# A change to a kernel

A Trainium2 kernel in Tile. Each change is traced through the code before it is run; then its result is given, and at the end why.

## The inputs

From the reference program:

~~~python
kernel_name = 'mk_gnn_preln_d1_gnn_r8_ca77dd'
_drawn_inputs = setup_inputs
def setup_inputs(seed: int=0):
    np.random.seed(seed)
    _w = jnp.asarray
    def _rec_inputs():
        import jax
        import jax.numpy as jnp
        _gk = jax.random.key(seed)
        x = -0.000202 + 1 * jax.random.normal(jax.random.fold_in(_gk, 1), (6250, 128), jnp.float32)
        src = jax.random.randint(jax.random.fold_in(_gk, 2), (200000,), 0, 6250, jnp.int32)
        dst = jnp.minimum((6250 * jax.random.uniform(jax.random.fold_in(_gk, 3), (200000,)) ** 2.0).astype(jnp.int32), 49999)
        _o = jnp.argsort(dst, stable=True)
        src = src[_o]
        dst = dst[_o]
        edge_attr_20 = jax.random.uniform(jax.random.fold_in(_gk, 11), (200000, 20), jnp.float32, 0.0, 1)
        edge_weight1 = jax.random.uniform(jax.random.fold_in(_gk, 13), (200000, 1), jnp.float32, 0.0, 1)
        return (x, src, dst, edge_attr_20, edge_weight1)
    x, src, dst, edge_attr_20, edge_weight1 = _rec_inputs()
    def _L0_gnn_setup():
        import jax, jax.numpy as jnp
        import numpy as np
        N_ATOMS = 6250
        N_PAIRS = 200000
        F = 128
        NF = 128
        RBF = 20
        LOG2 = float(np.log(2.0))
        def shifted_softplus(x):
            return jax.nn.softplus(x) - LOG2
        key = jax.random.key(seed)
        ks = jax.random.split(key, 12)
        inv = lambda n: 1.0 / np.sqrt(n)
        return {'atomic_embedding': jax.random.normal(ks[0], (N_ATOMS, F), jnp.float32), 'pair_indices': jax.random.randint(ks[1], (2, N_PAIRS), 0, N_ATOMS, jnp.int32), 'f_ij': jax.random.uniform(ks[2], (N_PAIRS, RBF), jnp.float32), 'f_ij_cutoff': jax.random.uniform(ks[3], (N_PAIRS, 1), jnp.float32), 'W_in': jax.random.normal(ks[4], (F, NF), jnp.float32) * inv(F), 'W_f1': jax.random.normal(ks[5], (RBF, NF), jnp.float32) * inv(RBF), 'b_f1': jnp.zeros((NF,), jnp.float32), 'W_f2': jax.random.normal(ks[6], (NF, NF), jnp.float32) * inv(NF), 'b_f2': jnp.zeros((NF,), jnp.float32), 'W_o1': jax.random.normal(ks[7], (NF, F), jnp.float32) * inv(NF), 'b_o1': jnp.zeros((F,), jnp.float32), 'W_o2': jax.random.normal(ks[8], (F, F), jnp.float32) * inv(F), 'b_o2': jnp.zeros((F,), jnp.float32)}
    _L0_gnn_all = _L0_gnn_setup()
    _L0_gnn_in = {k: v for k, v in _L0_gnn_all.items() if k in ('W_in', 'W_f1', 'b_f1', 'W_f2', 'b_f2', 'W_o1', 'b_o1', 'W_o2', 'b_o2')}
    del _L0_gnn_all
    return {'x': x, 'src': src, 'dst': dst, 'edge_attr_20': edge_attr_20, 'edge_weight1': edge_weight1, 'L0_gnn_W_in': _L0_gnn_in['W_in'], 'L0_gnn_W_f1': _L0_gnn_in['W_f1'], 'L0_gnn_b_f1': _L0_gnn_in['b_f1'], 'L0_gnn_W_f2': _L0_gnn_in['W_f2'], 'L0_gnn_b_f2': _L0_gnn_in['b_f2'], 'L0_gnn_W_o1': _L0_gnn_in['W_o1'], 'L0_gnn_b_o1': _L0_gnn_in['b_o1'], 'L0_gnn_W_o2': _L0_gnn_in['W_o2'], 'L0_gnn_b_o2': _L0_gnn_in['b_o2']}
def setup_inputs(seed=0):
    import zlib
    import numpy as np
    out = dict(_drawn_inputs(seed))
    spreads = {'L0_gnn_b_f1': (0.0, 0.1),
     'L0_gnn_b_f2': (0.0, 0.1),
     'L0_gnn_b_o1': (0.0, 0.1),
     'L0_gnn_b_o2': (0.0, 0.1)}
    factors = {}
    for name, (base, spread) in spreads.items():
        noise = np.random.default_rng([zlib.crc32(name.encode()), seed]).standard_normal(out[name].shape)
        drawn = base * np.exp(spread * noise) if base else spread * noise
        out[name] = jnp.asarray(drawn.astype(out[name].dtype))
    for name, factor in factors.items():
        out[name] = (out[name] * factor).astype(out[name].dtype)
    return out
~~~

## The kernel

This version passes the check below. Parts that the changes do not touch are left out, as marked.

~~~python
from contextlib import ExitStack
import concourse.bass as bass
import concourse.tile as tile
from concourse import mybir
from concourse._compat import with_exitstack
F32 = mybir.dt.float32
BF16 = mybir.dt.bfloat16
I32 = mybir.dt.int32
I16 = mybir.dt.int16
F16 = mybir.dt.float16
AF = mybir.ActivationFunctionType
ALU = mybir.AluOpType
AX = mybir.AxisListType
PSUM = bass.MemoryType.PSUM
DRAM = bass.MemoryType.DRAM
SP = mybir.EngineType.SP
EPS = 1e-5
P = 128
SC = 1024
SEG = 512
GRP = 16
CAP = 32
BCAP = 16
# ... lines 24 to 34 stand in the diff
    "pm": (1, "D2"), "rem1": (2, "DM"), "rem2": (2, "DR"), "ext": (2, "AX"), "p0": (3, "PE2"), "p1": (3, "PE2"),
    "p2": (4, "PE1"), "p3": (4, "PE1"), "o0": (4, "A0"), "o1": (4, "A0"), "o2": (5, "L"), "o3": (5, "A0"), "rg0": (4, "A1"), "rg1": (5, "A1"),
    "over_pe": (1, "PE1"), "over_out": (1, "PE1"), "over_idx": (5, "DM"), "over_dg": (6, "L"), "over_row": (6, "PE2"),
    "over_eq": (1, "D0"), "over_sum": (8, "PE2"), "over_copy": (1, "A0"), "over_ji": (2, "DM"), "over_int": (3, "AX"),
    "so0": (-4, "D2"), "so1": (-2, "D2"), "so2": (-1, "DR"), "evac": (1, "DM"), "unit": (0, "PE2"), "rk_group": (-6, "DR"),
    "rk_local": (-2, "D2"), "rk_count": (-5, "PE2"), "rk_own": (-4, "D0"), "rk_over": (-2, "PE2"), "rk_slot": (-1, "D1"),
    "stat": (-1, "DR"), "rs0": (0, "AX"), "norm": (0, "D2"), "tp": (1, "PE2"), "relu": (2, "AE"), "mm": (2, "PE1"),
    "x1": (3, "L"), "rm": (3, "D0"), "x2": (3, "A2"), "x3": (4, "DR"), "fmax": (3, "D2"), "f1": (0, "A1"),
    "f2": (0, "D2"), "f3": (1, "A2"), "f4": (1, "D2"), "l_eq": (1, "DM"), "l_count": (2, "PE2"), "l_dup": (1, "D0"),
    "l_scan": (1, "D1"), "l_before": (1, "PE2"), "l_index": (1, "D0"), "l_id": (2, "DR"), "l_place": (4, "PE2"),
    "l_take": (1, "D0"), "l_dg": (0, "AE"), "l_same": (1, "D0"), "l_sum": (1, "PE2"), "l_copy": (1, "L"),
    "l_ji": (1, "DM"), "l_int": (4, "L"),
}
UCLASS = 0
LSHIFT = 0
MAGIC = 12582912.0
BIG = 1024
SW = 16
LEARLY = 12
LLAG = 12
LASTLAG = 5
LCAP = 7
LZERO = (9, 11, 13, 41)
PW = 387
MW = 388
PREP_GAP = 15
TAIL_AHEAD = 6
WIN = 21
WSEG = 256
HB = 64
NR = 3 * WIN
NACC = 4
FPARTS = ((0, 3), (3, 2), (5, 1))
CQ = 16
EARLY_N = 256
ZMAX = 59.5
HALF_AT = 64
@with_exitstack
def tile_gnn(ctx: ExitStack, tc: tile.TileContext, x, fB, cT, srcT, srcr, srci, dstr, win_, wf1, wf2, bias, bo1c, wo1,
             wo2, consts, ident, cmap, out, n_edges):
    nc = tc.nc
    N = out.shape[0]
    NP = x.shape[0]
    NB, RB, BE = fB.shape
    EP = NB * BE
    KF = 6 * RB
    K1 = KF + 3
    FE = RB * BE // P
    NSC = EP // SC
    HALF = NSC // 2
    spread = big(NSC)
    NCH = -(-n_edges // P)
    NQ = -(-NCH // 4)
    NPT = NP // P
    groups = node_groups(NP)
    tgroups = [(g * 512, min(4, (NP - g * 512) // P)) for g in range(-(-NP // 512))]
    NG = len(groups)
    caps = base_caps(NP, NSC)
    ACC_R = NP + P
    GN = NP // GRP
    ZR = 10 if ACC_R % 10 == 0 else 1
    ZEARLY = 3
    K1_END, K2_END, K3_END = 0, 16, 100
    Z2, Z3 = range(ZR), range(14, 14 + 3 * ZR, 3)
    mpq = sorted_quads(NQ)
    mpi = {q: n for n, q in enumerate(mpq)}
    rounds = unit_rounds(mpq)
    uslots = unit_slots(rounds)
    units = {i for us in uslots for i in us}
    mbufs = [max(len(qs) + sum(q > qs[-1] and q + 4 <= us[2 * j + 1] for q in mpq) for qs, us in zip(rounds, uslots))
             for j in range(2)]
    splain = [q for q in range(NQ) if q not in mpi]
    plain = {q: n for n, q in enumerate(splain)}
    NS = len(splain)
    SR = -(-NS // 2)
    LB, LE = listed(NS) if spread else (0, 0)
    CE = min(128, EP // P) if spread else EP // P
    CB = min(4 * NS + 64, EP // P) if spread else 0
    lend = splain[LE - 1] if LE else 0
    scat = [0] * (NQ + 60)
# ... lines 115 to 133 left out
    wk = edge.enter_context(tc.tile_pool(name="wk", bufs=2))
    sp_ = edge.enter_context(tc.tile_pool(name="sp", bufs=4))
    ps = edge.enter_context(tc.tile_pool(name="ps", bufs=2, space=PSUM))
# ... lines 137 to 165 left out
    iotw = cp.tile([P, GN // 2 + SLOTS], F16, name="iot")
    iot = iotw[:, GN // 2:]
# ... lines 168 to 246 left out
        hps = ps.tile([P, 4, P], F32, tag="B", name="hps", bufs=4)
# ... lines 248 to 257 left out
        xps = ps.tile([P, 4, P], F32, tag="B", name="xps", bufs=4)
# ... lines 259 to 388 left out
        t = ps.tile([P, 512], F32, tag="B", name="lcnt", bufs=4)
# ... lines 390 to 394 left out
    def l_dup(w, g):
        if g == 0:
            lst["dup", w] = sp_.tile([P, 4 * SW], F32, tag="ldup", name="ldup", bufs=2)
        gg = (LB + SW * w) // 4 + g
        nc.vector.tensor_scalar(lst["dup", w][:, 16 * g:16 * g + 16], lst.pop(("cnt", gg))[:, :16], wgt2, None,
                                op0=ALU.is_ge)
    def l_scan(w):
        n = 4 * wsize[w]
        dup = lst["dup", w][:, :n]
        j = sp_.tile([P, 4 * SW], F32, tag="lj", name="lj", bufs=1)[:, :n]
        nc.vector.tensor_tensor_scan(j, dup, dup, 0.0, op0=ALU.add, op1=ALU.max)
        jd = sp_.tile([P, 4 * SW], BF16, tag="ljd", name="ljd", bufs=1)[:, :n]
        nc.vector.tensor_tensor(jd, j, dup, op=ALU.mult)
        tot = sp_.tile([P, 1], BF16, tag="ltot", name="ltot", bufs=1)
        nc.vector.tensor_copy(tot, j[:, n - 1:])
        lst["j", w], lst["jd", w], lst["tot", w] = j, jd, tot
    def l_before(w):
        t = ps.tile([P, 512], F32, tag="B", name="lpre", bufs=4)
        nc.tensor.matmul(t[:, 0:1], tri, lst.pop(("tot", w)), start=True, stop=True)
        lst["pre", w] = t
    def l_index(w):
        n0 = 4 * (LB + SW * w)
        n = 4 * wsize[w]
        dup, j, pre = lst.pop(("dup", w))[:, :n], lst.pop(("j", w)), lst.pop(("pre", w))[:, 0:1]
        row = sp_.tile([P, 4 * SW], F32, tag="lrow", name="lrow", bufs=1)[:, :n]
        nc.vector.tensor_scalar(row, j, pre, None, op0=ALU.add)
        oh = sp_.tile([P, P + LCAP + 1], BF16, tag="loh", name="loh", bufs=1)
        nc.vector.tensor_scalar(oh[:, :P + LCAP], iotl, pre, None, op0=ALU.is_equal)
        bad = sp_.tile([P, 4 * SW], F32, tag="lbad", name="lbad", bufs=1)[:, :n]
        nc.vector.tensor_scalar(bad, row, float(P), None, op0=ALU.is_gt)
        nc.vector.scalar_tensor_tensor(bad, j, float(LCAP), bad, op0=ALU.is_gt, op1=ALU.max)
        nc.vector.tensor_scalar(row, row, float(l_base(w) - 1), None, op0=ALU.add)
        nc.vector.scalar_tensor_tensor(j, row, trash, bad, op0=ALU.subtract, op1=ALU.mult)
        nc.vector.tensor_tensor(row, row, j, op=ALU.subtract)
        nc.vector.tensor_tensor(row, row, dup, op=ALU.mult)
        ji = sp_.tile([P, 4 * SW], I32, tag="lji", name="lji", bufs=2)[:, :n]
        nc.vector.tensor_tensor(ji, row, srcT_sb[:, n0:n0 + n], op=ALU.max)
        nc.vector.tensor_tensor(dropT[:, n0:n0 + n], bad, dup, op=ALU.mult)
        lst["ji", w], lst["oh", w] = ji, oh
    def l_id(w):
        n0 = 4 * (LB + SW * w)
        jd = lst.pop(("jd", w))
        own = sp_.tile([P, LCAP], F32, tag="lown", name="lown", bufs=1)
        n = 4 * wsize[w]
        t = wk.tile([P, 4 * SW], BF16, tag="lsel", name="lsel", bufs=1)[:, :n]
        for k in range(LCAP):
            nc.vector.scalar_tensor_tensor(t, jd, float(k + 1), srcT_sb[:, n0:n0 + n], op0=ALU.is_equal,
                                           op1=ALU.mult, accum_out=own[:, k:k + 1])
        two = sp_.tile([P, LCAP, 2], BF16, tag="ltwo", name="ltwo", bufs=1)
        nc.vector.tensor_copy(two[:, :, 0], own)
        nc.vector.tensor_tensor(two[:, :, 1], own, two[:, :, 0], op=ALU.subtract)
        lst["two", w] = two
    def l_place(w):
        t = ps.tile([P, 512], F32, tag="B", name="lid", bufs=4)
        oh, two = lst.pop(("oh", w)), lst.pop(("two", w))
        for k in range(LCAP):
            o = LCAP - 1 - k
            nc.tensor.matmul(t[:, 0:2], oh[:, o:o + P], two[:, k], start=(k == 0), stop=(k == LCAP - 1))
        lst["lid", w] = t
    def l_take(w):
        nc.vector.tensor_reduce(idl[:, w:w + 1], lst.pop(("lid", w))[:, 0:2], axis=AX.X, op=ALU.add)
    def l_load(j):
        t_ = wk.tile([P, NACC, P], F32, tag="lm", name="lm", bufs=2)
        lst["m", j] = t_
        for k in range(NACC):
            o = l_base(j)
            nc.sync.dma_start(t_[:, k], accs[k][o:o + P, :])
    def l_start(j):
        mp["L", j] = {"so": idl[:, j:j + 1]}
    def l_dg(j):
        dg = wk.tile([P, P], F32, tag="ldg", name="ldg", bufs=1)
        nc.scalar.mul(dg, idt, idl[:, j:j + 1])
        mp["L", j]["dg"] = dg
    def l_same(j):
        eq = wk.tile([P, P], F32, tag="leq", name="leq", bufs=1)
        nc.vector.tensor_scalar(eq, mp["L", j].pop("row")[:, :P], idl[:, j:j + 1], None, op0=ALU.is_equal)
        mp["L", j]["eq"] = eq
    def l_sum(j):
        t = ps.tile([P, 512], F32, tag="B", name="lsum", bufs=4)
        for k in range(NACC):
            nc.tensor.matmul(t[:, :P], mp["L", j]["eq"], lst["m", j][:, k], start=(k == 0), stop=(k == NACC - 1))
        nc.tensor.matmul(t[:, P:P + 1], mp["L", j]["eq"], wgt, start=True, stop=True)
        mp["L", j]["sum"] = t
    def l_copy(j):
        s = sp_.tile([P, 132], F32, tag="os", name="os", bufs=6)
        nc.scalar.copy(s[:, :P + 1], mp["L", j].pop("sum")[:, :P + 1])
        mp["L", j]["os"] = s
    def l_ji(j):
        jd = sp_.tile([P, 2], F32, tag="ojd", name="ojd", bufs=5)
        nc.vector.tensor_scalar(jd[:, 0:1], idl[:, j:j + 1], trash, None, op0=ALU.subtract)
        nc.vector.scalar_tensor_tensor(jd[:, 1:2], mp["L", j]["os"][:, P:P + 1], wgt2, jd[:, 0:1], op0=ALU.is_lt,
                                       op1=ALU.mult)
        mp["L", j]["jd"] = jd
    def nchunks(q):
        return min(4, NCH - 4 * q)
    def s2_pe_x(q):
        wn = loads[q // 2][2]
        j = q % 2
        xg = ps.tile([P, 4, P], F32, tag="A", name="xg", bufs=4)
        W = ps.tile([P, 4, P], F32, tag="A", name="W", bufs=4)
        a, b = j * HB, (1 - j) * HB
        nc.tensor.matmul(W.rearrange("p c f -> p (c f)"), onesb[b:b + HB],
                         b2rep[b:b + HB].rearrange("k c f -> k (c f)"), start=True, stop=False)
        for c in range(4):
            nc.tensor.matmul(xg[:, c, :], st[q]["oh"][a:a + NR, c * P:(c + 1) * P], wn[a:a + NR, c * P // seg_of(q // 2), :],
                             start=True, stop=True)
        st[q]["xg"] = xg
        st[q]["W"] = W
    def s2_pe_w(q):
        W = st[q]["W"]
        for c in range(4):
            nc.tensor.matmul(W[:, c, :], st[q]["a"][:, c * P:(c + 1) * P], w2, start=False, stop=(c == 3))
    def s2_copy(q):
        xc = wk.tile([P, 4, P], F32, tag="xc", name="xc")
        for c in range(4):
            nc.scalar.mul(xc[:, c, :], st[q]["xg"][:, c, :], late["c", q // CQ][:, 4 * (q % CQ) + c:4 * (q % CQ) + c + 1])
        st[q]["xc"] = xc
    def s2_m(q):
        if q in mpi:
            m = part_new(q)
        elif plainq(q):
            m = ms[plain[q] % 2]
        else:
            m = sp_.tile([P, 4, 132], F32, tag="s", name="s", bufs=6)
        nc.vector.tensor_tensor(m[:, :, :P], st[q]["W"], st[q]["xc"], op=ALU.mult)
        st[q]["m"] = m
    def s3_pe(q):
        if not plainq(q):
            return
        m = st[q]["m"]
        st[q]["p"] = []
        for h in range(2):
            pp = ps.tile([P, 2, 256], F32, tag="B", name="pp", bufs=4)
            for c in range(2):
                k = 2 * h + c
                nc.tensor.matmul(pp[:, c, :129], st[q]["eq"][:, k, :], m[:, k, :129], start=True, stop=True)
            st[q]["p"].append(pp)
    def s3_copy(q, h):
        if not plainq(q):
            return
        if h == 0:
            st[q]["s"] = sp_.tile([P, 4, 132], F32, tag="s", name="s", bufs=6)
        nc.scalar.copy(st[q]["s"][:, 2 * h:2 * h + 2, :129], st[q]["p"][h][:, :, :129])
    def s3_idx(q):
        if not plainq(q):
            return
        s = st[q]["s"]
        jf = sp_.tile([P, 4], F32, tag="jf", name="jf")
        g = plain[q] // 4
        if late.get("jg") != g:
            late["jg"] = g
            late["jd"] = sp_.tile([P, 16], F32, tag="jd", name="jd", bufs=2)
            n16 = min(16, 4 * NS - 16 * g)
            nc.vector.tensor_scalar(late["jd"][:, :n16], srcT_sb[:, 16 * g:16 * g + n16], trash, None,
                                    op0=ALU.subtract)
        k = 4 * (plain[q] % 4)
        jd = late["jd"][:, k:k + 4]
        nc.vector.scalar_tensor_tensor(jf, s[:, :, 128], wgt2, jd, op0=ALU.is_lt, op1=ALU.mult)
        st[q]["jf"] = jf
    def s3_ji(q):
        if not plainq(q):
            return
        ji = sp_.tile([P, 4], I32, tag="ji", name="ji", bufs=6)
        nc.scalar.activation(ji, st[q]["jf"], AF.Identity, bias=trash)
        st[q]["ji"] = ji
    def acc_of(k):
        if k < K1_END:
            return 0
# ... lines 563 to 577 left out
    def rank_group(r):
        qs = mpq[RKQ * r:RKQ * r + RKQ]
        nc4 = 4 * len(qs)
        srcf = wk.tile([P, 4 * RKQ], F32, tag="srcf", name="srcf", bufs=1)
        o = 4 * (NS + RKQ * r)
        nc.vector.tensor_scalar(srcf[:, :nc4], srcT_sb[:, o:o + nc4], float(GN // 2), None, op0=ALU.subtract)
        srcf = srcf[:, :nc4]
        cnt = wk.tile([P, 4 * RKQ], F32, tag="cnt", name="cnt", bufs=1)[:, :nc4]
        nc.vector.tensor_scalar(cnt, srcf, 1.0 / GN, 0.5 / GN, op0=ALU.mult, op1=ALU.add)
# ... lines 587 to 591 left out
        rk[r] = {"G": G[:, :nc4], "n": nc4, "qs": qs, "srcf": srcf, "cnt": cnt}
    def rank_local(r):
        nc4 = rk[r]["n"]
        ext = exts[r % 2]
        nc.vector.scalar_tensor_tensor(ext[:, :nc4, 1], rk[r]["cnt"], float(-GN), rk[r]["srcf"], op0=ALU.mult,
# ... lines 597 to 616 left out
        t = ps.tile([P, 512], F32, tag="B", name="rkp", bufs=4)
# ... lines 618 to 622 left out
        nc.vector.tensor_reduce(rank, rk[r]["ps"][:, :n * GRP].rearrange("p (x g) -> p x g", g=GRP), axis=AX.X,
                                op=ALU.max)
# ... lines 625 to 628 left out
        t = ps.tile([P, 512], F32, tag="B", name="rko", bufs=4)
# ... lines 630 to 646 left out
        nc.vector.tensor_copy(dropT[:, o:o + n], tn)
        rk[r] = {"pos": pos, "ext": rk[r]["ext"]}
    def perm_oh(q):
        r, j = divmod(mpi[q], RKQ)
        pm = pg.tile([P, 4, SLOTS], BF16, tag="pm", name="pm")
        for c in range(4):
            nc.vector.tensor_scalar(pm[:, c], iotp, rk[r]["pos"][:, 4 * j + c:4 * j + c + 1], None,
                                    op0=ALU.is_equal)
        mp.setdefault(q, {})["pm"] = pm
    def high(t):
        return t.bitcast(BF16)[:, :, 1::2]
    def part_new(q):
        mp.setdefault(q, {})["pt"] = pg.tile([P, 4, MW], F32, tag="pt", name="pt")
        return mp[q]["pt"]
    def part_rem(q, k):
        pt = mp[q]["pt"]
        a = pt[:, :, (k - 1) * P:k * P]
        nc.vector.tensor_tensor(pt[:, :, k * P:(k + 1) * P], a, high(a), op=ALU.subtract)
        if k == 2:
            del st[q]
    def part_ext(q):
        r, j = divmod(mpi[q], RKQ)
        nc.scalar.copy(mp[q]["pt"][:, :, 3 * P:MW], rk[r]["ext"][:, 4 * j:4 * j + 4])
    def permute(q, k):
        h, s = divmod(k, 2)
        t = ps.tile([P, 512], F32, tag="B", name="pq", bufs=4)
        for c in (2 * h, 2 * h + 1):
            nc.tensor.matmul(t[:, :MW], mp[q]["pm"][:, c, s * P:(s + 1) * P], high(mp[q]["pt"][:, c:c + 1, :MW])[:, 0],
                             start=(c == 2 * h), stop=(c == 2 * h + 1))
        mp[q]["q", k] = t
    def perm_out(q, k):
        h, s = divmod(k, 2)
        if s == 0:
            mp[q]["sg", h] = wk.tile([P, 2, MW], BF16, tag="eq", name="sg", bufs=4)
        nc.scalar.copy(mp[q]["sg", h][:, s], mp[q].pop(("q", k))[:, :MW])
    def regroup(q, h):
        sg = mp[q].pop(("sg", h))
        for j in range(2):
            if h == 0:
                mp[q]["ms", j] = wk.tile([P, 2, MW], BF16, tag=f"ms{j}", name="mst", bufs=mbufs[j])
            nc.sync.dma_start(mp[q]["ms", j][h::2].rearrange("p s f -> p (s f)"),
                              sg[j * HB:(j + 1) * HB].rearrange("p s f -> p (s f)"))
    def over_pe(q):
        qs = mpq[mpi[q] // 2 * 2:mpi[q] + 1]
        t = ps.tile([P, 512], F32, tag="B", name="po", bufs=4)
        for p in qs:
            for c in range(4):
                nc.tensor.matmul(t[:, :PW], mp[p]["pm"][:, c, GRP * BCAP:], high(mp[p]["pt"][:, c:c + 1, :PW])[:, 0],
                                 start=(p == qs[0] and c == 0), stop=(p == q and c == 3))
        mp[q]["po"] = t
    def over_out(q):
        nc.scalar.copy(mos[mpi[q] // 2 % 2][:, :PW], mp[q].pop("po")[:, :PW])
    def over_idx(q):
        mo = mos[mpi[q] // 2 % 2]
        so = sp_.tile([P, 1], F32, tag="ovs", name="ovs", bufs=5)
        nc.vector.scalar_tensor_tensor(so, mo[:, PW - 1:PW], float(GN), mo[:, PW - 2:PW - 1], op0=ALU.mult, op1=ALU.add)
        mp[q]["so"] = so
    def over_dg(q):
        jd = sp_.tile([P, 2], F32, tag="ojd", name="ojd", bufs=5)
        nc.scalar.activation(jd[:, 0:1], mp[q]["so"], AF.Identity, bias=off)
        mp[q]["jd"] = jd
    def over_row(q):
        t = ps.tile([P, 512], F32, tag="B", name="orow", bufs=4)
        if q in mpi:
            mo = mos[mpi[q] // 2 % 2]
            for k in range(2):
                nc.tensor.matmul(t[:, :P], mo[:, PW - 2 + k:PW - 1 + k].to_broadcast([P, P]), unit2[:, k],
                                 start=(k == 0), stop=(k == 1))
        else:
            nc.tensor.matmul(t[:, :P], onesf, mp[q]["dg"], start=True, stop=True)
        mp[q]["row"] = t
    def over_eq(q):
        eq = wk.tile([P, P], BF16, tag="oeq", name="oeq", bufs=1)
        nc.vector.tensor_scalar(eq, mp[q].pop("row")[:, :P], mp[q]["so"], None, op0=ALU.is_equal)
        mp[q]["eq"] = eq
    def over_sum(q):
        t = ps.tile([P, 512], F32, tag="B", name="osum", bufs=4)
        mo = mos[mpi[q] // 2 % 2]
        nc.tensor.matmul(t[:, :P + 4], mp[q]["eq"], mo[:, 2 * P:], start=True, stop=False)
        nc.tensor.matmul(t[:, :P], mp[q]["eq"], mo[:, P:2 * P], start=False, stop=False)
        nc.tensor.matmul(t[:, :P], mp[q]["eq"], mo[:, :P], start=False, stop=True)
        mp[q]["sum"] = t
    def over_copy(q):
        s = sp_.tile([P, 132], F32, tag="os", name="os", bufs=6)
        nc.scalar.copy(s[:, :P + 4], mp[q].pop("sum")[:, :P + 4])
        mp[q]["os"] = s
    def over_ji(q):
        s, jd = mp[q]["os"], mp[q]["jd"]
        nc.vector.scalar_tensor_tensor(jd[:, 1:2], s[:, P + 3:P + 4], wgt2, jd[:, 0:1], op0=ALU.is_lt, op1=ALU.mult)
    def over_int(q):
        ji = sp_.tile([P, 1], I32, tag="oji", name="oji", bufs=5)
        nc.scalar.activation(ji, mp[q]["jd"][:, 1:2], AF.Identity, bias=trash)
        mp[q]["ji"] = ji
    def over_scatter(q):
        scatter(mp[q]["os"][:, :P], mp[q]["ji"][:, 0:1])
# ... lines 742 to 748 stand in the diff
    un = {}
    def unit_pe(r, s, half):
        if half == 0:
            un[r, s] = []
            for g in range(4):
                t = ps.tile([P, 512], F32, tag="A" if r == len(rounds) - 1 and s % 2 else "B", name="un", bufs=4)
                un[r, s].append(t)
        ts = un[r, s]
        qs = rounds[r]
        n = (len(qs) + 1) // 2
        for q in qs[n:] if half else qs[:n]:
            for k in range(3):
                for g in range(4):
                    v = slice(g * CAP, (g + 1) * CAP)
                    nc.tensor.matmul(ts[g][:, :GN], mp[q]["ms", s // 2][v, s % 2, k * P:(k + 1) * P], mp[q]["oh"][v],
                                     start=(q == qs[0] and k == 0), stop=(q == qs[-1] and k == 2))
    def unit(r, s, i):
        unit_pe(r, s, 0)
        if first <= i < NQ:
            s2_pe_x(i)
        unit_pe(r, s, 1)
    def unit_evac(r, s):
        for g, t in enumerate(un.pop((r, s))):
            o = (8 * (s % 2) + 4 * (s // 2) + g) * GN
            v = accT[:, o:o + GN]
            if r == 0:
                nc.vector.tensor_copy(v, t[:, :GN])
            else:
                nc.vector.tensor_tensor(v, t[:, :GN], v, op=ALU.add)
    def s3_scatter(q):
        if q in mpi:
            return
        if plainq(q):
            for c in range(nchunks(q)):
                scatter(st[q]["s"][:, c, :P], st[q]["ji"][:, c:c + 1])
        else:
            w, k = divmod(plain[q] - LB, SW)
            for c in range(nchunks(q)):
                scatter(st[q]["m"][:, c, :P], lst["ji", w][:, 4 * k + c:4 * k + c + 1], l_base(w) + P)
        del st[q]
    idx = {}
    late = {}
    def load_idx(s, lo, hi, tag, **kw):
        dst_sb = pg.tile([HALF, hi - lo], I32, tag=tag, name="dst_sb", **kw)
        nc.sync.dma_start(dst_sb, dstr[s * HALF:(s + 1) * HALF, lo:hi])
        idx[s, lo] = dst_sb
    def c_load(b):
        n = min(4 * CQ, EP // P - 4 * CQ * b)
        t_ = ld.tile([P, 4 * CQ], F32, tag="cb", name="cb", bufs=2)
        nc.sync.dma_start(t_[:, :n], cT[:, 4 * CQ * b:4 * CQ * b + n])
        late["c", b] = t_
    def src_cols(a, b):
        t_ = wk.tile([P, b - a], I32, tag="lm", name="srci", bufs=2)
        nc.sync.dma_start(t_, srcT[:, a:b])
        late["srci", a] = t_
    def src_narrow(a, b, eng):
        eng.tensor_copy(srcT_sb[:, a:b], late["srci", a])
    def src_rows(tag, cast_tag):
        src_i = pg.tile([SR, SC], I32, tag=tag, name="src_i")
        nc.sync.dma_start(src_i, srci[:SR, :])
        late["src_i"] = src_i, cast_tag
    def src_cast(eng):
        src_i, tag = late.pop("src_i")
        s16 = pg.tile([SR, SC], I16, tag=tag, name="s16")
        eng.tensor_copy(s16, src_i)
        nc.sync.dma_start(src16[:SR, :], s16)
    with tc.manual_schedule():
        nc.scalar.preload_act_table_set("natural_log_exp_and_others")
        nc.gpsimd.memset(zero, 0.0)
        nc.gpsimd.iota(iotw, pattern=[[1, GN // 2 + SLOTS]], base=-(GN // 2), channel_multiplier=0, allow_small_or_imprecise_dtypes=True)
        fts = []
        for i in range(2):
            ft_ = cp.tile([P, 2 * SC], BF16, name=f"ft{i}")
            fts.append(ft_)
            nc.gpsimd.memset(ft_[96:P, :], 1.0)
        for j in range(ZEARLY):
            zero_piece(nc.gpsimd, 0, j)
        xt_load(0)
        nc.scalar.dma_start(con, consts)
        fb_load(0)
# ... lines 829 to 916 left out
        def consts_later():
# ... lines 918 to 920 left out
            nc.vector.tensor_scalar(unit2[:, 1], iot[:, :P], lane, float(GN), op0=ALU.is_equal, op1=ALU.mult)
            for mo_ in mos:
                nc.vector.tensor_copy(mo_[:, PW:PW + 1], wgt)
            nc.vector.tensor_scalar(iotl, iotw[:, GN // 2:GN // 2 + P + LCAP], float(LCAP - 1), None, op0=ALU.subtract)
# ... lines 925 to 1013 left out
            bps = ps.tile([P, 4, P], F32, tag="B", name="bps", bufs=4)
# ... lines 1015 to 1025 left out
            t_ = ps.tile([P, 512], F32, tag="B", name="gps", bufs=4)
# ... lines 1027 to 1035 left out
            t_ = ps.tile([P, 512], F32, tag="B", name="lps", bufs=4)
# ... lines 1037 to 1047 left out
            tp = ps.tile([P, 4, P], F32, tag="B", name="rtp", bufs=4)
# ... lines 1049 to 1186 left out
        for r, us in enumerate(uslots):
            for s, k in enumerate(us):
                for h in range(3):
                    d, point = AT[f"so{h}"]
# ... lines 1191 to 1197 left out
        first = min(2, NQ) if spread else 0
        for q in range(first):
# ... lines 1200 to 1203 left out
        for q in range(first):
# ... lines 1205 to 1208 left out
        if first and mpq:
            rank_group(0)
            rank_local(0)
        for q in range(first):
            s2_m(q)
        if first and mpq:
            rank_count(0)
        for q in range(first):
            s1_eq(q)
        if first and mpq:
            rank_own(0)
        for q in range(first):
# ... lines 1221 to 1226 left out
        if first and mpq:
            rank_over(0)
            rank_slot(0)
        s1_pe(first)
        for i in range(max(NQ + 7, last + 22, r0_end + 2, lend + 24)):
# ... lines 1232 to 1235 left out
            if first <= i < NQ:
                s1_oh(i)
            run(i, "D1")
            if first <= i - 1 < NQ:
                s1_eq(i - 1)
            run(i, "PE0")
            if first <= i - 1 < NQ and i - 1 not in units:
                s2_pe_x(i - 1)
            if first <= i and i + 1 < NQ:
                s1_pe(i + 1)
            if first <= i - 1 < NQ:
                s2_pe_w(i - 1)
            run(i, "PEZ")
            if first <= i < NQ:
# ... lines 1250 to 1254 left out
            if first <= i - 3 < NQ and not full[i - 1]:
# ... lines 1256 to 1258 left out
            if first <= i - 4 < NQ:
                s3_ji(i - 4)
            run(i, "A1")
            if first <= i - 1 < NQ:
# ... lines 1263 to 1265 left out
            if first <= i - 1 < NQ:
                s2_m(i - 1)
            if first <= i - 3 < NQ:
# ... lines 1269 to 1272 left out
            if first <= i - 2 < NQ:
# ... lines 1274 to 1280 left out
            if first <= i - 4 < NQ and plainq(i - 4):
                s3_scatter(i - 4)
            if first <= i - 2 < NQ and i - 2 not in mpi and not plainq(i - 2):
# ... lines 1284 to 1366 left out
            pp = ps.tile([P, 132], F32, tag="B", name="fpp", bufs=4)
# ... lines 1368 to 1420 left out
            if g < WARM:
                nc.scalar.copy(oT[:, :T], tl[g]["tp"][:, :T])
            else:
                nc.vector.tensor_tensor(tiles(oT, T), tiles(tl[g]["tp"], T), nodes(accT, o, T), op=ALU.add)
            tl[g]["oT"] = oT.rearrange("p t f -> p (t f)")
        def t_z(g):
            w = tails[g][1] * P
            if g < WARM:
                nc.tensor.matmul(tl[g]["z"][:, :w], wo1_sb, tl[g]["oT"][:, :w], start=False, stop=True)
                return
            z = pt.tile([P, 512], F32, tag="z", name="tz", bufs=4)
            nc.tensor.matmul(z[:, :w], wo1_sb, tl[g]["oT"][:, :w], start=True, stop=True)
            tl[g]["z"] = z
        def t_ln(g):
            w = tails[g][1] * P
            z = tl[g]["z"]
            e = tk.tile([P, 512], F32, tag="e", name="te")
            nc.scalar.activation(e[:, :w], z[:, :w], AF.Abs, bias=bo1_sb)
            nc.scalar.activation(e[:, :w], e[:, :w], AF.Exp, scale=-1.0)
            l = tk.tile([P, 512], F32, tag="l", name="tl")
            nc.scalar.activation(l[:, :w], e[:, :w], AF.Ln, bias=half, scale=0.5)
            tl[g]["l"] = l
        def t_act(g):
            w = tails[g][1] * P
            a = tk.tile([P, 512], F32, tag="a", name="ta")
            nc.vector.scalar_tensor_tensor(a[:, :w], tl[g]["z"][:, :w], nbo1, tl[g]["l"][:, :w], op0=ALU.max,
                                           op1=ALU.add)
            tl[g]["act"] = a
        def t_y(g):
            y = pt.tile([P, 4, P], F32, tag="y", name="ty")
            for t in range(tails[g][1]):
                nc.tensor.matmul(y[:, t, :], tl[g]["act"][:, t * P:(t + 1) * P], wo2_sb, start=True, stop=True)
            tl[g]["y"] = y
        def t_out(g):
            o, T, xg, t0 = tails[g]
            w = T * P
            y = tk.tile([P, 4, P], F32, tag="yo", name="yo")
            nc.vector.tensor_tensor(y[:, :T], tl[g]["y"][:, :T], xl[xg][:, t0:t0 + T], op=ALU.add)
            if N - o >= w:
                nc.sync.dma_start(rows(out, o, T), wide(y[:, :T], T))
            else:
                n = min(T, 2)
                for h in range(T // n):
                    b = o + h * n * P
                    full, rest = divmod(min(max(N - b, 0), n * P), n)
                    if full:
                        nc.sync.dma_start(out[b:b + full * n, :].rearrange("(p t) f -> p t f", t=n),
                                          y[:full, h * n:(h + 1) * n])
                    if rest:
                        nc.sync.dma_start(out[b + full * n:b + full * n + rest, :].rearrange("(p t) f -> p t f", p=1),
                                          y[full:full + 1, h * n:h * n + rest])
            del tl[g]
        for g in range(min(TAIL_AHEAD, TG)):
            for k in (1, 2, 3):
                t_load(g, k)
        for g in range(WARM):
            t_own(g)
        for j in range(-1, TG + 4):
            if TAIL_AHEAD <= j + TAIL_AHEAD < TG:
                for k in (1, 2, 3):
                    t_load(j + TAIL_AHEAD, k)
            if j + 1 < TG:
                t_sum1(j + 1)
                t_sum2(j + 1)
            if 0 <= j < TG:
                t_tp(j)
            if 0 <= j - 1 < TG:
                t_cp(j - 1)
                t_z(j - 1)
            if 0 <= j - 3 < TG:
                t_act(j - 3)
                t_y(j - 3)
            if 0 <= j - 1 < TG:
                t_ln(j - 1)
            if 0 <= j - 4 < TG:
                t_out(j - 4)
def sorted_quads(nq):
    qs, q = [], MP0
    while q < nq - MPEND:
        qs.append(q)
# ... lines 1501 to 1509 stand in the diff
    end = rounds[-1][-1]
    grouped = {q for qs in rounds for q in qs}
    out, used = [], set()
    for r, qs in enumerate(rounds):
        a = qs[-1] + ULAG
        last = r == len(rounds) - 1
        step = 2 if last else min(RND // 2, (rounds[r + 1][-1] - qs[-1]) / 4)
        us = []
        for s in range(4):
            i = a - int(-s * step)
            if not last and not UCLASSES[UCLASS](i, grouped) and UCLASSES[UCLASS](i + 1, grouped):
                i += 1
            while i in used:
                i += 1
            used.add(i)
            us.append(i)
        out.append(us)
    return out
def listed(ns):
    return LEARLY, ns // 4 * 4
def unit_its(qs):
    return {i for us in unit_slots(unit_rounds(qs)) for i in us}
def clear(i, busy, n=1):
    while any(i + k in busy for k in range(n)):
        i += 1
    return i
def node_groups(n):
    first = min(EARLY_N, n)
    return [(0, first // P)] + [(o, min(2, (n - o) // P)) for o in range(first, n, 256)]
def big(n_sc):
    return n_sc >= 64
def prep_start(g):
    busy = unit_its(sorted_quads(4 * PREP_GAP * (g + 8)))
    return clear(7 + PREP_GAP * (g - 1), busy, 2) - 1
def base_caps(n, n_sc):
    groups = node_groups(n)
    caps = []
    for s in range(n_sc):
        ready = n
        if big(n_sc) or s < 2:
            for g in range(1, len(groups)):
                if prep_start(g) + 3 >= 2 * s - 4:
                    ready = groups[g][0]
                    break
        caps.append(ready - WIN)
    return caps
def _layout(inputs):
    import numpy as np
    p = "L0_gnn_"
    x = np.asarray(inputs["x"])
    src, dst = np.asarray(inputs["src"]), np.asarray(inputs["dst"])
    f, c = np.asarray(inputs["edge_attr_20"]), np.asarray(inputs["edge_weight1"])
    n, e = x.shape[0], src.shape[0]
    rb = f.shape[1]
    be = 4 * SC
    np_ = -(-n // P) * P
    ep = -(-e // be) * be
    pad = ep - e
    xp = np.pad(x, ((0, np_ - n), (0, 0)))
    fp = np.pad(f, ((0, pad), (0, 0)))
    srcp = np.concatenate([src, (np.arange(pad) * (n // P) % n).astype(src.dtype)])
    dstp = np.pad(dst, (0, pad), mode="edge")
    n_sc = ep // SC
    caps = np.array(base_caps(np_, n_sc), np.float32)
    lane = np.arange(P)
    con = np.zeros((P, 16), np.float32)
    con[:, 0] = lane % HB // 3
    con[:, 1] = np.power(3.0, 63.0 - lane)
    con[:, 2] = 2.0 * con[:, 1]
    con[:, 3] = np_ + lane
    con[:, 4] = 0.5
    con[:, 13] = lane
    con[:, 14] = np_ // GRP // 2 - con[:, 3]
    con[:6 * rb, 15] = 1.0 / 6
    con[6 * rb:6 * rb + 3, 15] = 1.0 / 3
    nch = -(-e // P)
    nq = -(-nch // 4)
    mq = sorted_quads(nq)
    order = [q for q in range(nq) if q not in mq] + mq + list(range(nq, ep // P // 4))
    cols = np.array([4 * q + c for q in order for c in range(4)])
# ... lines 1590 to 1635 left out
~~~

## The check

Each version is built for the chip and then run in the instruction-level simulator with its race detector on. The run must end, and the outputs must be finite and agree with the reference within bounds. A version can fail by a data race, a semaphore race, a deadlock, NaN or inf, wrong values, a read of memory that it has not written, or a refusal by the build. The simulator fills memory that was never written with NaN and refuses most reads of bytes that still belong to an earlier tile. Tile gives a tile its slot at its first write; tiles of one tag take their slots in the order in which the code first writes them, while other ready work may be reordered; a deadlock over slots is found when the kernel is built.

## Change 1, to the kernel above

~~~diff
--- before.py
+++ after.py
@@ -24,11 +24,10 @@
 OVC = 128
 SLOTS = GRP * BCAP + OVC
 MP0 = 2
-MPGAPS = tuple(1 if k in (45, 93, 140, 187) else 2 for k in range(200))
+MPGAPS = tuple(1 if k in (93, 127) else 2 for k in range(200))
 MPEND = 1
 RND = 8
-RFIRST = 4
-RLAST = 2
+RLAST = 3
 RKQ = 8
 ULAG = 7
 AT = {
@@ -742,7 +741,7 @@
     def unit_oh(r, s, h):
         qs = rounds[r]
         for q in qs[h * len(qs) // 3:(h + 1) * len(qs) // 3]:
-            so = wk.tile([P, GN], BF16, tag="so", name="so", bufs=RND + RLAST)
+            so = wk.tile([P, GN], BF16, tag="so", name="so", bufs=RND + 2)
             w = mp[q]["ms", s // 2][:, s % 2].bitcast(F32)
             nc.vector.tensor_scalar(so, iotw[:, :GN], w[:, 3 * P // 2:3 * P // 2 + 1], None, op0=ALU.is_equal)
             mp[q]["oh"] = so
@@ -1501,9 +1500,8 @@
         q += MPGAPS[(len(qs) - 1) % len(MPGAPS)]
     return qs
 def unit_rounds(qs):
-    first, qs = ([qs[:RFIRST]], qs[RFIRST:]) if len(qs) > RFIRST else ([], qs)
     n = max(1, (len(qs) + RND - 1 - RLAST) // RND)
-    return first + [qs[RND * r:RND * (r + 1)] for r in range(n - 1)] + [qs[RND * (n - 1):]]
+    return [qs[RND * r:RND * (r + 1)] for r in range(n - 1)] + [qs[RND * (n - 1):]]
 UCLASSES = (lambda i, g: i in g and i - 3 not in g, lambda i, g: i in g, lambda i, g: i not in g,
             lambda i, g: True, lambda i, g: i not in g and i - 3 not in g)
 def unit_slots(rounds):
~~~

### Trace

1. The hunks.
 - `MPGAPS` has gaps of 1 at k = 93 and 127, formerly 45, 93, 140 and 187. This changes `mpq`, `splain`, `NS`, `listed` and the `_layout` order.
 - `RFIRST` goes, and `RLAST` is 3.
 - The `so` tag in `wk` keeps 10 slots, now written as `RND + 2`.
 - `unit_rounds` no longer splits off a first round of 4.

2. Sizes: `NCH` = 1563, `NQ` = 391, `NP` = 6272, `GN` = 392. In `sorted_quads`, q of index m is 2 + 2m minus the ones passed. Before, four ones gave m up to 195, so 196 quads ending at 388. After, two ones give q = 2m at the end, m up to 194, so 195 quads ending at 388. `_layout` calls the same function, so the column order follows the kernel.

3. Is the listed range still legal? `NS` goes from 195 to 196 and `LE` from 192 to 196, so `lend` = `splain[195]` = 390. The window span `LE - LB` = 184 still needs 12 windows of `SW` = 16. Quad 390 has `nchunks` = 3, and `s3_scatter` sends only those three. The loop bound carries `lend + 24` = 414. `wsize` and the window launches are left out; the printed lines show no index out of range.

4. Rank groups: ceil(195/8) = 25, the last with 3 quads and `nc4` = 12. Tiles are cut by `:nc4`, and `o + nc4` = 4·(196 + 192) + 12 = 1564 = 4·391. This closes.

5. Rounds: `n = (195 + 8 - 1 - 3) // 8` = 199 // 8 = 24. There are 23 rounds of 8 (184 quads), and the last holds 195 − 184 = 11. Before, the 192 remaining quads gave n = 197 // 8 = 24 and a last round of 8.

6. Do the `ms` buffers hold 11? `mbufs` is computed from the rounds. A middle round has `us[1]` = end + 11, which admits 3 more quads, so 11. `us[3]` = end + 19 admits 7 more, so 15. The last round needs 11 of each. Both counts suffice.

7. Does `so` hold 11? `unit_oh` takes `qs[0:3]`, `qs[3:7]` and `qs[7:11]`: 3 + 4 + 4 = 11 tiles per s against 10 slots. `unit_pe` reads `mp[q]["oh"]` for each q in a single call to `unit`, and that key is single per q, so all 11 writes of one s are coded before its first matmul. The eleventh write, for `qs[10]`, takes the slot of `qs[0]`, whose readers are the twelve matmuls of `qs[0]` in `unit_pe(r, s, 0)`, coded later.

8. Can TensorE reach those matmuls while VectorE is held? The matmul of `qs[0]` needs its own `oh`, already written, and all four `un` banks, because g runs 0 to 3 inside each k. It does not need `qs[10]`. On that account alone the wait resolves. The remaining question is whether anything ahead of it needs VectorE work queued behind the eleventh `so`.

9. Last round: a = 388 + 7 = 395, units at 395, 397, 399 and 401. With `so2` at (-1, "DR"), the eleventh write sits at iteration 394, if the left-out lines after `AT[f"so{h}"]` keep it there. For quad 388, `over_row` at (6, "PE2") is iteration 394 and fills a tag "B" bank. Its reader `over_eq` is a VectorE op listed at (1, "D0"), naturally the next iteration, 395, if counted from the row. The s = 0 unit asks tag "B" for all four banks at 395 "PE2", so the `orow` bank must be released first.

10. Followed through: `so` number 11 waits for the matmuls of `qs[0]`; these wait for the bank of `orow`; that bank waits for `over_eq`; `over_eq` stands behind `so` number 11 on VectorE. The same shape can arise at s = 2 (iteration 399, tag "B") with the listed rows and `l_same`. With at most 10 quads no such wait existed. The exact launch offsets are left out, so the ring is likely but not certain.

11. Values: the first-round evac still copies at `r == 0`, later ones add. Accumulation flags use `qs[0]` and `qs[-1]`, right for 11 quads. No wrong value appears.

12. The weighing: indices, layout and flags close. What stands is 11 live `oh` tiles on 10 slots, with the banks of the first reader apparently freed only by VectorE work behind the blocked write. The forecast is a slot deadlock found at the build; a pass would need those banks free before the eleventh write.

Verdict before the run: it deadlocks (chance of passing: 37 in 100).

### Result

The version deadlocked.

~~~text
DeadlockException: Deadlock detected!
Tile un_39682 (needed by I-39686, InstMatmult from kernel.py::762) is waiting for a slot of tag 'B' of pool 'ps' (bufs=4); all of that tag's slots are held by orow_39668, un_39679, un_39680, un_39681.
Tile so_39662 (needed by I-39663, InstTensorScalarPtr from kernel.py::746) is waiting for a slot of tag 'so' (without tag= or offset=, a tile's tag is its name) of pool 'wk' (bufs=10); all of that tag's slots are held by so_39565, so_39567, so_39569, so_39642, so_39644, so_39646, so_39648, so_39656, so_39658, so_39660.
If the tiles on a line above must be live at the same time, raise bufs= for their tag or give some of them another tag.
  line 1630, in kernel: with tile.TileContext(nc) as tc:
~~~

## Trying a fix

Steps 7 to 10 found it. The message's ten `so` tiles, from so_39565 to so_39660, fill `bufs=RND + 2`, so so_39662 is step 7's eleventh write. un_39682 is the fourth `un` bank, and orow_39668 is the bank of steps 9 and 10. The tag needs `RND + RLAST` = 11 slots.

~~~diff
--- before.py
+++ after.py
@@ -742,5 +742,5 @@
         qs = rounds[r]
         for q in qs[h * len(qs) // 3:(h + 1) * len(qs) // 3]:
-            so = wk.tile([P, GN], BF16, tag="so", name="so", bufs=RND + 2)
+            so = wk.tile([P, GN], BF16, tag="so", name="so", bufs=RND + RLAST)
             w = mp[q]["ms", s // 2][:, s % 2].bitcast(F32)
             nc.vector.tensor_scalar(so, iotw[:, :GN], w[:, 3 * P // 2:3 * P // 2 + 1], None, op0=ALU.is_equal)
~~~

All 11 one-hot tiles of one s fit, so the eleventh write no longer waits and VectorE can reach the read that frees the `orow` bank. The slot adds 784 bytes of data per partition, and the SBUF total rests on left-out lines. With no spare slot, the first writes of the next s wait for this unit's matmuls; a second ring could show there if a bank's VectorE reader stands behind them. A pass is more likely than not. Chance of passing: 73 in 100.

The patched version passed the check.

The run confirms that the eleventh slot removes the deadlock and that it fits in SBUF with no second ring at the build; the patched version was not run on a chip. The patch cures the fault for the check and keeps the round of 11, giving up one more slot, 784 bytes of data per partition. "`orow_39668` is the bank of steps 9 and 10" rests on left-out launch lines: the message names neither a quad nor a list window.

## Why change 1 failed

The rule that decides the case comes from the check's text: a tile takes its slot at its first write, in coded order. When more tiles of one tag than it has slots are written before their first reader, a later write waits for that reader; under `tc.manual_schedule()`, which holds each engine to the written order, the build deadlocks if the reader in turn waits for work behind that write. Before the change the last round held 8 quads, because 196 - 4 = 192 with n = 24, so the same 10 slots left two spare. The VectorE link of the ring is inferred from the code.

On a chip. The build stops while the instructions are being ordered, so no program exists and nothing reaches a chip.

The trace in hindsight. The forecast was right. Steps 5 and 7 decided it, and steps 9 and 10 supplied the bank that closes the ring. The patched version adds only the slot and passes.

Step 6 is false: "A middle round has `us[1]` = end + 11, which admits 3 more quads, so 11" omits the `UCLASSES[UCLASS]` shift. In a middle round whose quads around it stay two apart, that shift makes it end + 12, admitting 4 more, so 12; likewise `us[3]` is end + 20, admitting 8, so 16. The buffers still suffice.

Step 9 guessed at left-out launch lines in placing `over_row` of quad 388 and `over_eq`. The message confirms an `orow` bank in the ring, but does not say which quad or list window it serves, nor whether s is 0 or 2.

To carry over. When a change alters how items are grouped into rounds, recount the largest round and compare it with the slots of each tag whose tiles are all written before their first reader. If it exceeds them, check whether anything that reader needs, such as a PSUM bank, comes free only through work queued behind the blocked write.
